# Second-layer attention loop: the q/k inverse root-mean-square moves to a ScalarE Ln/Exp seed with one VectorE Newton step, low weight parts trail by one trip, and a token store is issued later

A Trainium2 kernel in raw Bass, reviewed for correctness before it was run.

## The reference

~~~python
import numpy as np
import jax
import jax.numpy as jnp
def _softmax(x, axis=-1):
    return jax.nn.softmax(x, axis=axis)
def _gelu(x):
    return jax.nn.gelu(x, approximate=True)
def _silu(x):
    return jax.nn.silu(x)
def _sigmoid(x):
    return jax.nn.sigmoid(x)
def _layernorm(x, axis=-1, eps=1e-05):
    m = jnp.mean(x, axis=axis, keepdims=True)
    v = jnp.var(x, axis=axis, keepdims=True)
    return (x - m) / jnp.sqrt(v + eps)
def _scatter_add(tgt, idx, src, axis=0):
    return tgt.at[idx].add(src)
def _segment_sum(src, seg, n):
    return jax.ops.segment_sum(src, seg, n)
kernel_name = 'mk_adaln_ffn_d2_seqx_r8_590d56'
def setup_inputs(seed: int=0):
    np.random.seed(seed)
    _w = jnp.asarray
    def _rec_inputs():
        import jax
        import jax.numpy as jnp
        _rk = jax.random.key(seed)
        x = 7.22e-05 + 1 * jax.random.normal(jax.random.fold_in(_rk, 1), (16, 128, 256), jnp.float32)
        _lenS = 128 - jax.random.randint(jax.random.fold_in(_rk, 7), (16,), 0, max(1, 128 // 4) + 1, jnp.int32)
        _lenS2 = 128 - jax.random.randint(jax.random.fold_in(_rk, 8), (16,), 0, max(1, 128 // 4) + 1, jnp.int32)
        cond_2048 = jax.random.bernoulli(jax.random.fold_in(_rk, 11), 0.5063, (16, 256)).astype(jnp.float32)
        return (x, cond_2048)
    x, cond_2048 = _rec_inputs()
    def _L0_cond_setup():
        import jax, jax.numpy as jnp
        import numpy as np
        NH = 8
        NEG = -1e+30
        key = jax.random.key(seed)
        k1, k2, k3, k4 = jax.random.split(key, 4)
        B, D, T = (4, 128, 256)
        x = jax.random.normal(k1, (B, D, T), dtype=jnp.float32)
        mask = jax.random.randint(k2, (B, T), 0, 2).astype(jnp.float32)
        lim = float(np.sqrt(6.0 / (D + D)))
        Wq = jax.random.uniform(k3, (D, D), dtype=jnp.float32, minval=-lim, maxval=lim)
        Wo = jax.random.uniform(k4, (D, D), dtype=jnp.float32, minval=-lim, maxval=lim)
        return {'x': x, 'mask': mask, 'Wq': Wq, 'Wo': Wo}
    _L0_cond_all = _L0_cond_setup()
    _L0_cond_in = {k: v for k, v in _L0_cond_all.items() if k in ('Wq', 'Wo')}
    del _L0_cond_all
    def _L0_ffn_setup():
        import jax, jax.numpy as jnp
        import numpy as np
        HIDDEN = 256
        INTER = 688
        LUT_SIZE = 16
        def _ghost_linear(x, idx, lut):
            w = lut[idx]
            return jnp.einsum('bsh,oh->bso', x, w)
        key = jax.random.key(seed)
        k_x, k_lut, k_g, k_u, k_d = jax.random.split(key, 5)
        x = jax.random.normal(k_x, (2, 512, HIDDEN), dtype=jnp.float32)
        lut = jax.random.normal(k_lut, (LUT_SIZE,), dtype=jnp.float32) * 0.02
        gate_idx = jax.random.randint(k_g, (INTER, HIDDEN), 0, LUT_SIZE, dtype=jnp.int32)
        up_idx = jax.random.randint(k_u, (INTER, HIDDEN), 0, LUT_SIZE, dtype=jnp.int32)
        down_idx = jax.random.randint(k_d, (HIDDEN, INTER), 0, LUT_SIZE, dtype=jnp.int32)
        return {'x': x, 'lut': lut, 'gate_idx': gate_idx, 'up_idx': up_idx, 'down_idx': down_idx}
    _L0_ffn_all = _L0_ffn_setup()
    _L0_ffn_in = {k: v for k, v in _L0_ffn_all.items() if k in ('lut', 'gate_idx', 'up_idx', 'down_idx')}
    del _L0_ffn_all
    def _L1_cond_setup():
        import jax, jax.numpy as jnp
        import numpy as np
        HEADS = 16
        EPS = 1e-06
        def _rms_norm(x, g):
            xf = x.astype(jnp.float32)
            y = xf * jax.lax.rsqrt(jnp.mean(xf * xf, axis=-1, keepdims=True) + EPS)
            return y.astype(x.dtype) * g
        key = jax.random.key(seed)
        ks = jax.random.split(key, 6)
        b, n, dim, emb_dim = (4, 256, 256, 256)
        d_head = dim // HEADS
        return {'x': jax.random.normal(ks[0], (b, n, dim), jnp.float32), 'emb': jax.random.normal(ks[1], (b, 1, emb_dim), jnp.float32), 'W_emb': jax.random.normal(ks[2], (emb_dim, 2 * dim), jnp.float32) * emb_dim ** (-0.5), 'b_emb': jnp.zeros((2 * dim,), jnp.float32), 'g_norm': jnp.ones((dim,), jnp.float32), 'W_qkv': jax.random.normal(ks[3], (dim, 3 * dim), jnp.float32) * dim ** (-0.5), 'g_q': jnp.ones((d_head,), jnp.float32), 'g_k': jnp.ones((d_head,), jnp.float32), 'W_out': jax.random.normal(ks[4], (dim, dim), jnp.float32) * dim ** (-0.5)}
    _L1_cond_all = _L1_cond_setup()
    _L1_cond_in = {k: v for k, v in _L1_cond_all.items() if k in ('W_emb', 'b_emb', 'g_norm', 'W_qkv', 'g_q', 'g_k', 'W_out')}
    del _L1_cond_all
    def _L1_ffn_setup():
        import jax, jax.numpy as jnp
        import numpy as np
        D_MODEL = 256
        D_FF = 1024
        N_EXPERTS = 4
        B, S = (2, 256)
        key = jax.random.key(seed)
        ks = jax.random.split(key, 6)
        scale = 0.02
        return {'hidden_states': jax.random.normal(ks[0], (B, S, D_MODEL), dtype=jnp.float32), 'Wr': jax.random.normal(ks[1], (D_MODEL, N_EXPERTS), dtype=jnp.float32) * scale, 'br': jnp.zeros((N_EXPERTS,), dtype=jnp.float32), 'Wg': jax.random.normal(ks[2], (N_EXPERTS, D_MODEL, D_FF), dtype=jnp.float32) * scale, 'Wu': jax.random.normal(ks[3], (N_EXPERTS, D_MODEL, D_FF), dtype=jnp.float32) * scale, 'Wd': jax.random.normal(ks[4], (N_EXPERTS, D_FF, D_MODEL), dtype=jnp.float32) * scale}
    _L1_ffn_all = _L1_ffn_setup()
    _L1_ffn_in = {k: v for k, v in _L1_ffn_all.items() if k in ('Wr', 'br', 'Wg', 'Wu', 'Wd')}
    del _L1_ffn_all
    return {'x': x, 'cond_2048': cond_2048, 'L0_cond_Wq': _L0_cond_in['Wq'], 'L0_cond_Wo': _L0_cond_in['Wo'], 'L0_ffn_lut': _L0_ffn_in['lut'], 'L0_ffn_gate_idx': _L0_ffn_in['gate_idx'], 'L0_ffn_up_idx': _L0_ffn_in['up_idx'], 'L0_ffn_down_idx': _L0_ffn_in['down_idx'], 'L1_cond_W_emb': _L1_cond_in['W_emb'], 'L1_cond_b_emb': _L1_cond_in['b_emb'], 'L1_cond_g_norm': _L1_cond_in['g_norm'], 'L1_cond_W_qkv': _L1_cond_in['W_qkv'], 'L1_cond_g_q': _L1_cond_in['g_q'], 'L1_cond_g_k': _L1_cond_in['g_k'], 'L1_cond_W_out': _L1_cond_in['W_out'], 'L1_ffn_Wr': _L1_ffn_in['Wr'], 'L1_ffn_br': _L1_ffn_in['br'], 'L1_ffn_Wg': _L1_ffn_in['Wg'], 'L1_ffn_Wu': _L1_ffn_in['Wu'], 'L1_ffn_Wd': _L1_ffn_in['Wd']}
def reference(x, cond_2048, L0_cond_Wq, L0_cond_Wo, L0_ffn_lut, L0_ffn_gate_idx, L0_ffn_up_idx, L0_ffn_down_idx, L1_cond_W_emb, L1_cond_b_emb, L1_cond_g_norm, L1_cond_W_qkv, L1_cond_g_q, L1_cond_g_k, L1_cond_W_out, L1_ffn_Wr, L1_ffn_br, L1_ffn_Wg, L1_ffn_Wu, L1_ffn_Wd):
    import jax
    import jax.numpy as jnp
    def _L0_cond_ref(x, mask, Wq, Wo):
        import jax, jax.numpy as jnp
        import numpy as np
        NH = 8
        NEG = -1e+30
        B, D, T = x.shape
        dk = D // NH
        scale = 1.0 / jnp.sqrt(jnp.asarray(dk, x.dtype))
        xt = jnp.transpose(x, (0, 2, 1))
        q = xt @ Wq.T
        qh = q.reshape(B, T, NH, dk).transpose(0, 2, 1, 3)
        scores = scale * jnp.einsum('bhqd,bhkd->bhqk', qh, qh)
        cmask = mask[:, None, None, :]
        rmask = mask[:, None, :, None]
        logits = (scores * cmask + (1.0 - cmask) * NEG) * rmask
        attn = jax.nn.softmax(logits, axis=-1)
        ctx = jnp.einsum('bhqk,bhkd->bhqd', attn, qh)
        ctx = ctx.transpose(0, 2, 1, 3).reshape(B, T, D)
        out = ctx @ Wo.T
        return jnp.transpose(out, (0, 2, 1))
    def _L0_ffn_ref(x, lut, gate_idx, up_idx, down_idx):
        import jax, jax.numpy as jnp
        import numpy as np
        HIDDEN = 256
        INTER = 688
        LUT_SIZE = 16
        def _ghost_linear(x, idx, lut):
            w = lut[idx]
            return jnp.einsum('bsh,oh->bso', x, w)
        gate = _ghost_linear(x, gate_idx, lut)
        up = _ghost_linear(x, up_idx, lut)
        h = jax.nn.silu(gate) * up
        return _ghost_linear(h, down_idx, lut)
    def _L1_cond_ref(x, emb, W_emb, b_emb, g_norm, W_qkv, g_q, g_k, W_out):
        import jax, jax.numpy as jnp
        import numpy as np
        HEADS = 16
        EPS = 1e-06
        def _rms_norm(x, g):
            xf = x.astype(jnp.float32)
            y = xf * jax.lax.rsqrt(jnp.mean(xf * xf, axis=-1, keepdims=True) + EPS)
            return y.astype(x.dtype) * g
        b, n, dim = x.shape
        h = HEADS
        d = dim // h
        scale_shift = emb @ W_emb + b_emb
        scale, shift = jnp.split(scale_shift, 2, axis=-1)
        xn = _rms_norm(x, g_norm) * (1.0 + scale) + shift
        qkv = xn @ W_qkv
        qkv = qkv.reshape(b, n, 3, h, d)
        q, k, v = jnp.moveaxis(qkv, 2, 0)
        q = jnp.swapaxes(q, 1, 2)
        k = jnp.swapaxes(k, 1, 2)
        v = jnp.swapaxes(v, 1, 2)
        q = _rms_norm(q, g_q)
        k = _rms_norm(k, g_k)
        logits = jnp.einsum('bhqd,bhkd->bhqk', q, k) * d ** (-0.5)
        attn = jax.nn.softmax(logits, axis=-1)
        o = jnp.einsum('bhqk,bhkd->bhqd', attn, v)
        o = jnp.swapaxes(o, 1, 2).reshape(b, n, dim)
        return o + o @ W_out
    def _L1_ffn_ref(hidden_states, Wr, br, Wg, Wu, Wd):
        import jax, jax.numpy as jnp
        import numpy as np
        D_MODEL = 256
        D_FF = 1024
        N_EXPERTS = 4
        B, S = (2, 256)
        b, s, d = hidden_states.shape
        x = hidden_states.reshape(-1, d)
        logits = x @ Wr + br
        probs = jax.nn.softmax(logits, axis=-1)
        top_w, top_idx = jax.lax.top_k(probs, 1)
        g = jnp.einsum('td,edf->tef', x, Wg)
        u = jnp.einsum('td,edf->tef', x, Wu)
        h = jax.nn.silu(g) * u
        y = jnp.einsum('tef,efd->ted', h, Wd)
        sel = jnp.take_along_axis(y, top_idx[:, :, None], axis=1)[:, 0]
        out = sel * top_w
        return out.reshape(b, s, d)
    x = x + _L0_ffn_ref(_L0_cond_ref(x, cond_2048, L0_cond_Wq, L0_cond_Wo), L0_ffn_lut, L0_ffn_gate_idx, L0_ffn_up_idx, L0_ffn_down_idx)
    x = x + _L1_ffn_ref(_L1_cond_ref(x, cond_2048[:, None, :], L1_cond_W_emb, L1_cond_b_emb, L1_cond_g_norm, L1_cond_W_qkv, L1_cond_g_q, L1_cond_g_k, L1_cond_W_out), L1_ffn_Wr, L1_ffn_br, L1_ffn_Wg, L1_ffn_Wu, L1_ffn_Wd)
    return x
_drawn_inputs = setup_inputs
def setup_inputs(seed=0):
    import zlib
    import numpy as np
    out = dict(_drawn_inputs(seed))
    spreads = {'L1_cond_b_emb': (0.0, 0.1),
     'L1_cond_g_norm': (1.0, 0.2),
     'L1_cond_g_q': (1.0, 0.2),
     'L1_cond_g_k': (1.0, 0.2),
     'L1_ffn_br': (0.0, 0.1)}
    factors = {}
    for name, (base, spread) in spreads.items():
        noise = np.random.default_rng([zlib.crc32(name.encode()), seed]).standard_normal(out[name].shape)
        drawn = base * np.exp(spread * noise) if base else spread * noise
        out[name] = jnp.asarray(drawn.astype(out[name].dtype))
    for name, factor in factors.items():
        out[name] = (out[name] * factor).astype(out[name].dtype)
    return out
~~~

## The kernel before

This version passed the check below.

Parts that the change does not touch are left out, as marked.

~~~python
from contextlib import ExitStack
import numpy as np
import concourse.bass as bass
from concourse import mybir
F32 = mybir.dt.float32
BF16 = mybir.dt.bfloat16
I32 = mybir.dt.int32
ALU = mybir.AluOpType
ACT = mybir.ActivationFunctionType
AX = mybir.AxisListType
P = 128
B, D, T = 16, 128, 256
KT = T // P
H0, DK0 = 8, 16
PAIRS = H0 // 2
SCALE0 = DK0 ** -0.5
INTER = 688
MT = -(-INTER // P)
MLAST = INTER - (MT - 1) * P
LUT = 16
H1, DK1 = 16, 16
EPS = 1e-6
E, FF = 4, 1024
FT = FF // P
TOK = B * D
CH = 512
TPC = CH // P
SLOTS = TOK // P + E - 1
ROW = 2 * T + 1
REST = ROW - T
NEG = 1e30
PBITS = P.bit_length() - 1
GCOLS = KT * INTER
LG = 8
LPC = 512 // (2 * LG)
LCOLS = LPC * LG
LUSED = 2 * GCOLS + MT * T
LCH = -(-LUSED // LCOLS)
WCOLS = LCH * LCOLS
LHOT = LPC * P
C_ID, C_TRI, C_EV, C_SEL = 0, P, 2 * P, 2 * P + 1
HS = 32
C_ROWS = C_SEL + HS
ROW_MAX, ROW_MAX_LOW, ROW_ABSENT = 3, 7, 11
GROUP = P // HS
RSQRT = 0x5f3759df
NEWTON = 3
C_V = C_ROWS + SLOTS
C_G = C_V + 1
C_R = C_G + LG
C_T = C_R + P
C_BV = C_T + 1
C_N = C_BV + B
# ... lines 54 to 68 left out
def program(nc, x, cond, condT, consts, wqT, woT, lut, idx_all, w_emb, b_emb, g_norm, w_qkv, g_q, g_k,
            w_out, w_outT, w_r, b_r, w_all, out, tok_x, tok_r, idx_low):
    with ExitStack() as ctx:
        def sb(name, shape, dt=F32):
            return ctx.enter_context(nc.sbuf_tensor(name, shape, dt))
        def sem(name):
            return ctx.enter_context(nc.semaphore(name))
        PA, PB, PC, PD = (ctx.enter_context(nc.psum_tensor(n, [P, 1024], F32)) for n in ("PA", "PB", "PC", "PD"))
# ... lines 77 to 82 left out
        HALF = E * KT * FF
# ... lines 84 to 99 left out
        PIECE = 3 * HALF // B
        SUB = PIECE // 3
# ... lines 102 to 127 left out
        SMALL = 5248
# ... lines 129 to 191 left out
        qk = part([P, 2, H1, DK1])
        q4 = part([P, H1, 4, DK1], BF16)
        k4 = part([P, H1, 4, DK1], BF16)
        qT = part([P, 1024], BF16)
        kT = part([P, 1024], BF16)
        v1 = vu[:].rearrange("p a k h d -> p a (k h) d")
        rden1 = sb("rden1", [P, H1])
        cq1 = part([P, H1 * HS])
        cn1 = part([P, T])
        oT = part([P, KT, P])
        lg = sb("lg", [P, B, E])
        wz = sb("wz", [P, 1])
        lmx = sb("lmx", [P, B])
        oh = sb("oh", [P, B, E])
        taken = sb("taken", [P, B])
        ex = sb("ex", [P, B, E])
        es = sb("es", [P, B])
        tot = sb("tot", [P, E, B])
        run = sb("run", [P, E, B])
        cnt = sb("cnt", [P, E], I32)
        ntile = sb("ntile", [P, E])
        first = sb("first", [P, E])
        place = sb("place", [P, B, E])
        slotf = sb("slotf", [P, B])
        slot = sb("slot", [P, B], I32)
# ... lines 217 to 230 left out
        xT_hi, xT_lo = (probs[:, 3, n * T:(n + 1) * T].bitcast(BF16).rearrange("p (n t) -> p n t", n=2) for n in range(2))
        yo = probs[:, 3, 512:1024].rearrange("p (n t) -> p n t", n=2)
        S = {}
        def new(*names):
            for n in names:
                S[n] = sem("s_" + n)
        new("warm", "x", "x_mid", "x_rest", "mk0", "mk1", "present", "minus_row", "wo1", "cst", "ck", "wq", "lut", "small3", "wqkv", "idx", "idxc", "idxs", "hot0", "hot1", "hot_first0", "hot_first1", "pad", "keep", "kept", "wkept", "ones", "init", "sel", "kprep",
            "lutl", "lutw", "onehot", "lmm", "w0",
            "xm", "xs0", "xs1", "pp", "ph", "pl", "pq", "k3", "sa", "max", "mc", "mt", "q2", "st", "ex", "v", "vu", "ctx", "cq", "rd", "cn", "ct",
            "wo", "c", "ch", "cl",
            "g", "sil", "u", "hf", "hh", "hl", "dn", "x1",
            "w2a", "w2r", "w2", "emb", "gcol", "gg", "gb", "gmx",
            "ssq", "rstd", "nwx", "xr", "xt3", "xnT", "qkv", "sq", "raw", "mean", "ms", "nw", "qkn", "qg", "h4", "l4",
            "qT", "qTe", "kTe", "s3", "e3", "v1", "c3", "cq1", "rd3", "on", "oT", "t3", "te3", "lg",
            "wst00", "wst10", "wst20", "wst01", "wst11", "wst21", "wsh0", "wsh1", "wsl0", "wsl1", "wsl2",
            "rv", "r", "rx", "rp", "te", "slot", "rows", "asel", "bsel", "inv", "tokn",
            "xld0", "xld1", "res0", "res1", "tT", "th", "tl", "gu", "gs", "uu", "hm", "hT", "hTh", "hTl", "y", "yo", "so0", "so1")
        def unless_first(engine, semaphore, count):
            if not (isinstance(count, int) and count <= 0):
                engine.wait_ge(semaphore, count)
        def hot_rows(c):
            return idx_low[:, bass.ds(c * LHOT, LHOT)].unsqueeze(1).broadcast_to([LG, LUT, LHOT])
        block = ctx.enter_context(nc.Block())
        LAST = B - 1
        U = B // 2
        @block.sync
        def _(sp):
            def load_x(b, par):
                sp.dma_start(xs[:, par, :], x[bass.ds(b, 1)].rearrange("b d t -> d (b t)")).then_inc(S[f"xs{par}"], 16)
            def load_mask(b, par):
                if not (isinstance(b, int) and b < 2):
                    sp.wait_ge(S["present"], b - 1)
                sp.dma_start(mk[:, par, :], cond[bass.ds(b, 1), :].broadcast_to([P, T])).then_inc(S[f"mk{par}"], 16)
            sp.dma_start(xall[:, 0:2], x[0:2].rearrange("b d t -> d b t")).then_inc(S["x"], 16)
            load_mask(0, 0)
            sp.dma_start(wq1[:], wqT).then_inc(S["wq"], 16)
            sp.dma_start(cst[:], consts).then_inc(S["cst"], 16)
            load_mask(1, 1)
            sp.dma_start(idx, idx_all.rearrange("g (v c) -> (g v) c", v=LUT)).then_inc(S["idx"], 16)
            sp.dma_start(xall[:, 2:4], x[2:4].rearrange("b d t -> d b t")).then_inc(S["x_mid"], 16)
            load_mask(2, 0)
            load_mask(3, 1)
            sp.dma_start(wo1[:], woT).then_inc(S["wo1"], 16)
            sp.dma_start(xall[:, 4:B], x[4:B].rearrange("b d t -> d b t")).then_inc(S["x_rest"], 16)
            load_x(0, 0)
            load_x(1, 1)
            def load_next(i, par, mask=True):
                if mask:
                    load_mask(i + 3, 1 - par)
                sp.wait_ge(S["v"], i)
                load_x(i + 1, 1 - par)
            with sp.Fori(1, U - 1) as u:
                load_next(2 * u - 1, 1)
                load_next(2 * u, 0)
            load_next(LAST - 2, 1, mask=False)
            load_next(LAST - 1, 0, mask=False)
            sp.wait_ge(S["x1"], B)
            sp.wait_ge(S["pad"], 32)
            sp.dma_start(tok_r[0:TOK, 0:T].rearrange("(b p) t -> p b t", p=P), rows[:, :, T:2 * T]).then_inc(S["keep"], 16)
            def keep_tokens(b):
                sp.wait_ge(S["te3"], b + 1)
                sp.dma_start(tok_x[bass.ds(b * P, P), :], rows[:, bass.ds(b, 1), 0:T].rearrange("p b t -> p (b t)")
                             ).then_inc(S["kept"], 16)
            def weight_pieces(u, par):
                for n in range(3):
                    if not (isinstance(u, int) and u < 2):
                        sp.wait_ge(S[f"wsl{n}"], u - 1)
                    sp.dma_start(wst[:, n, par * SUB:(par + 1) * SUB], w_all[:, bass.ds(u * PIECE + n * SUB, SUB)]
                                 ).then_inc(S[f"wst{n}{par}"], 16)
            weight_pieces(0, 0)
            weight_pieces(1, 1)
            weight_pieces(2, 0)
            weight_pieces(3, 1)
            with sp.Fori(2, U) as u:
                weight_pieces(2 * u, 0)
                keep_tokens(2 * u - 4)
                weight_pieces(2 * u + 1, 1)
                keep_tokens(2 * u - 3)
            for b in range(B - 4, B):
                keep_tokens(b)
            sp.wait_ge(S["rows"], 1)
            sp.dma_start(tok_r[0:TOK, T:REST].rearrange("(b p) t -> p b t", p=P), rows[:, :, 2 * T:ROW], allow_slow_non_contiguous=True).then_inc(S["wkept"], 16)
        @block.gpsimd
        def _(pool):
            nc.gpsimd.memset(ones[:], 1.0).then_inc(S["ones"], 1)
            nc.gpsimd.memset(wz[:], 0.0).then_inc(S["ones"], 1)
            nc.gpsimd.memset(pad, 0.0).then_inc(S["ones"], 1)
            def context_parts(b):
                pool.wait_ge(S["c"], b + 1)
# ... lines 320 to 323 left out
                pool.wait_ge(S["ch"], b + 1)
                nc.gpsimd.tensor_tensor(c_lo[:, :, o], c32, c_hi[:, :, o], ALU.subtract).then_inc(S["cl"], 1)
            def projected(b, par, half):
                pool.wait_ge(S[f"mk{par}"], 16 * half + 16)
                nc.gpsimd.tensor_tensor(xm[:, par, :].unsqueeze(1), xall[:, bass.ds(b, 1), :], mk[:, par, :].unsqueeze(1),
                                        ALU.mult).then_inc(S["xm"], 1)
                nc.gpsimd.tensor_copy(present[:, par, :], mk[:, par, :]).then_inc(S["present"], 1)
            def body(i, par, half, before=True, after=True):
                if before:
                    pool.wait_ge(S["ct"], i - 1)
                if after:
                    pool.wait_ge(S["pq"], 2 * i + 2)
                    projected(i + 2, par, half)
                if before:
                    context_parts(i - 2)
            pool.wait_ge(S["x"], 16)
            projected(0, 0, 0)
            projected(1, 1, 0)
            nc.gpsimd.memset(vu[:], 1.0).then_inc(S["ones"], 1)
            pool.wait_ge(S["idx"], 16)
            nc.gpsimd.tensor_copy(idxb, idx).then_inc(S["idxc"], 1)
            pool.wait_ge(S["idxc"], 1)
            pool.dma_start(idx_low.rearrange("g (v c) -> (g v) c", v=LUT), idxb).then_inc(S["idxs"], 16)
            pool.wait_ge(S["x_mid"], 16)
            pool.wait_ge(S["pq"], 2)
            projected(2, 0, 1)
            pool.wait_ge(S["idxs"], 16)
            for c in range(2):
                pool.dma_start(spread[:, c, :], hot_rows(c)).then_inc(S[f"hot_first{c}"], 16)
            body(1, 1, 1, before=False)
            pool.wait_ge(S["x_rest"], 16)
            body(2, 0, 2)
# ... lines 356 to 370 left out
            pool.wait_ge(S["ones"], 4)
            pool.dma_start(tok_x[TOK:TOK + 1, :], pad[:, 0:T]).then_inc(S["pad"], 16)
            pool.dma_start(tok_r[TOK:TOK + 1, :], pad).then_inc(S["pad"], 16)
            pool.wait_ge(S["x1"], B)
            def weight_high(u, par):
# ... lines 376 to 394 left out
            def scatter_out(j):
                pool.wait_ge(S["yo"], j + 1)
                pool.indirect_dma_start(out, bass.IndirectOffsetOnAxis(ap=tokn[:, j:j + 1], axis=0),
                                        yo[:, j % 2, :], None, bounds_check=TOK - 1,
                                        oob_is_err=False).then_inc(S[f"so{j % 2}"], 16)
            pool.wait_ge(S["pad"], 32)
            pool.wait_ge(S["kept"], 16 * B)
            pool.wait_ge(S["tokn"], 1)
            gather_in(0)
            gather_in(1)
            pool.wait_ge(S["keep"], 16)
            pool.wait_ge(S["wkept"], 16)
            gather_rest(0)
# ... lines 408 to 418 left out
        def _(act):
            act.dma_start(ck[:], condT).then_inc(S["ck"], 16)
            act.dma_start(lutc[:, 0:1], lut).then_inc(S["lut"], 16)
            act.wait_ge(S["ones"], 2)
            nc.scalar.activation(rden[:, 0:1], wz[:], ACT.Exp).then_inc(S["warm"], 1)
            def fixed():
                act.wait_ge(S["cst"], 16)
# ... lines 426 to 430 left out
            def stacks(b, par, h):
# ... lines 432 to 437 left out
                nc.scalar.activation(ks[:, par, o].rearrange("p (n t) -> p n t", n=2), both[:, :, 1, :], ACT.Identity,
                                     bias=cst[:, C_EV:C_EV + 1]).then_inc(S["k3"], 1)
            def values(b, par):
                act.wait_ge(S["v"], b + 1)
# ... lines 442 to 445 left out
            def exps(b, c, s):
                unless_first(act, S["ctx"], b)
                act.wait_ge(S["st"], 8 * b + 2 * c + (1 - s) + 1)
                o = slice(s * 512, (s + 1) * 512)
                nc.scalar.activation(probs[:, c, o], PC[:, o], ACT.Exp, scale=SCALE0).then_inc(S["ex"], 1)
            def context_out(b):
                act.wait_ge(S["wo"], b + 1)
# ... lines 453 to 465 left out
            act.wait_ge(S["ones"], 4)
            def body(i, par, before=True, after=True, first=False):
                if before:
                    load_hot(i + 1, 1 - par)
# ... lines 470 to 507 left out
            def sum_squares(b):
# ... lines 509 to 511 left out
                nc.scalar.activation(sqx[:].unsqueeze(1), rows[:, bass.ds(b, 1), T:2 * T], ACT.Square,
                                     scale=T ** -0.5, accum_out=ssq[:, bass.ds(b, 1)]).then_inc(S["ssq"], 1)
            def gate_chunk(c, between):
                for m in range(MT):
# ... lines 516 to 527 left out
            def scaled(b):
                unless_first(act, S["xt3"], b)
                fixed()
                nc.scalar.activation(xr.unsqueeze(1), rows[:, bass.ds(b, 1), T:2 * T], ACT.Copy, scale=rstd[:, bass.ds(b, 1)]
                                     ).then_inc(S["xr"], 1)
            def modulated(b, bank=PB):
                act.wait_ge(S["xt3"], b + 1)
                unless_first(act, S["qkv"], 2 * b)
                fixed()
                for kt in range(KT):
                    nc.scalar.activation(xnT[:, kt, :], bank[:, 512 + kt * P:512 + (kt + 1) * P], ACT.Identity,
                                         scale=gcol[:, kt, bass.ds(b, 1)], bias=scol[:, kt, bass.ds(b, 1)]).then_inc(S["xnT"], 1)
            def squares(b, bank=PB):
                act.wait_ge(S["qkv"], 2 * b + 1)
                unless_first(act, S["mean"], b)
                nc.scalar.activation(sq, bank[:, 0:512], ACT.Square, scale=DK1 ** -0.5).then_inc(S["sq"], 1)
                unless_first(act, S["qkn"], 2 * b)
                nc.scalar.copy(qk_raw.rearrange("p a h d -> p (a h d)"), bank[:, 0:512]).then_inc(S["raw"], 1)
            def values1(b, par, bank=PB):
                act.wait_ge(S["qkv"], 2 * b + 2)
                if not (isinstance(b, int) and b < 2):
                    act.wait_ge(S["c3"], b - 1)
                nc.scalar.copy(v1[:, par, :, 0:DK1], bank[:, 512:512 + T].rearrange("p (h d) -> p h d", h=H1)
                               ).then_inc(S["v1"], 1)
            def high_parts(b):
                act.wait_ge(S["qg"], b + 1)
                unless_first(act, S["qT"], 2 * b)
                unless_first(act, S["l4"], 2 * b)
                nc.scalar.copy(q4[:, :, 0:2, :], qk[:, 0].unsqueeze(2).broadcast_to([P, H1, 2, DK1])).then_inc(S["h4"], 1)
                act.wait_ge(S["qkn"], 2 * b + 2)
                nc.scalar.copy(k4[:, :, 0::2, :], qk[:, 1].unsqueeze(2).broadcast_to([P, H1, 2, DK1])).then_inc(S["h4"], 1)
            def exps1(b, par, c):
                act.wait_ge(S["s3"], 2 * b + c + 1)
# ... lines 561 to 568 left out
            def result(b):
                act.wait_ge(S["t3"], b + 1)
                fixed()
                nc.scalar.copy(rows[:, bass.ds(b, 1), 0:T], PD[:, 512:512 + T].unsqueeze(1)).then_inc(S["te3"], 1)
            def totals(c):
                for t in range(TPC):
# ... lines 575 to 577 left out
            def meanwhile3(m):
                if m == 0:
                    act.wait_ge(S["gcol"], 6)
                    act.wait_ge(S["rstd"], 2 + 3 * NEWTON)
                    scaled(0)
                if m == 1:
                    modulated(0, PD)
                if m == 2:
                    squares(0, PD)
                    scaled(1)
                if m == 3:
                    values1(0, 0, PD)
                    totals(2)
                if m == 4:
                    modulated(1, PD)
            gate_chunk(0, lambda m: context_out(LAST) if m == 1 else None)
            gate_chunk(1, earlier(1))
            gate_chunk(2, earlier(2))
            gate_chunk(3, meanwhile3)
            act.wait_ge(S["gb"], 1)
            def body1(i, par, before=True, after=2):
                if before:
                    result(i - 2)
                if after:
                    squares(i + 1)
                qT_out(i)
                if after >= 2:
                    scaled(i + 2)
                exps1(i, par, 0)
                if after:
                    values1(i + 1, 1 - par)
                if after >= 2:
                    modulated(i + 2)
                exps1(i, par, 1)
                if after:
                    high_parts(i + 1)
            high_parts(0)
            body1(0, 0, before=False)
            totals(3)
            body1(1, 1, before=False)
            act.wait_ge(S["rstd"], 2 * (2 + 3 * NEWTON))
            with act.Fori(1, U - 1) as u:
                body1(2 * u, 0)
# ... lines 621 to 625 left out
            act.wait_ge(S["rx"], 1)
            nc.scalar.activation(ex[:], ex[:], ACT.Exp).then_inc(S["rx"], 1)
            def x_high(j, par):
                act.wait_ge(S["tT"], j + 1)
# ... lines 630 to 655 left out
        def _(pe):
# ... lines 657 to 666 left out
            def place(b, par, h):
# ... lines 668 to 685 left out
                ins.then_inc(S["pq"], 1)
            def project_v(b, par, half):
                pe.wait_ge(S[f"xs{par}"], 16 * (half + 1))
                unless_first(pe, S["cq"], b)
                for kt in range(KT):
# ... lines 691 to 736 left out
            def max_rows(b):
# ... lines 738 to 740 left out
                M = PD[:, 512:1024].bitcast(BF16)
# ... lines 742 to 1049 left out
        def _(dve):
# ... lines 1051 to 1106 left out
            def normalise(b, step):
# ... lines 1108 to 1119 left out
                else:
                    dve.wait_ge(S["cn"], b + 1)
                    unless_first(dve, S["wo"], b)
                    v.transpose(cT, cn).then_inc(S["ct"], 1)
            def body(i, par, half, before=True, after=True):
                if before:
                    normalise(i - 2, 0)
# ... lines 1127 to 1163 left out
            for kt in range(KT):
                v.tensor_tensor(w2[:, kt, kt * P:(kt + 1) * P], w2[:, kt, kt * P:(kt + 1) * P], ident, ALU.add
                                ).then_inc(S["w2a"], 1)
                v.tensor_tensor(w2T[:, kt, kt * P:(kt + 1) * P], w2T[:, kt, kt * P:(kt + 1) * P], ident, ALU.add
                                ).then_inc(S["w2a"], 1)
            v.tensor_tensor(gg[:], gqk[:, 0], gqk[:, 1], ALU.mult).then_inc(S["gg"], 1)
            dve.wait_ge(S["gg"], 1)
            v.tensor_reduce(gb[:], gg[:], AX.X, ALU.max, apply_absolute_value=True).then_inc(S["gmx"], 1)
            dve.wait_ge(S["gmx"], 1)
            v.tensor_scalar(gb[:], gb[:], -(DK1 ** 0.5), None, ALU.mult).then_inc(S["gb"], 1)
            for n in range(4):
                normalise(LAST, n)
            def modulation():
                dve.wait_ge(S["emb"], 1)
                for kt in range(KT):
                    v.tensor_scalar(gcol[:, kt, :], PC[:, kt * B:(kt + 1) * B], bemb[:, kt:kt + 1], 1.0, ALU.add, ALU.add
                                    ).then_inc(S["gcol"], 1)
                    v.tensor_scalar(scol[:, kt, :], PC[:, (KT + kt) * B:(KT + kt + 1) * B], bemb[:, KT + kt:KT + kt + 1], None,
                                    ALU.add).then_inc(S["gcol"], 1)
                dve.wait_ge(S["w2r"], 1)
                v.tensor_copy(w2[:, :, T:T + E], PC[:, 512:512 + KT * E].rearrange("p (k e) -> p k e", k=KT)).then_inc(S["w2"], 1)
                dve.wait_ge(S["gcol"], 4)
                for kt in range(KT):
                    v.tensor_scalar(gcol[:, kt, :], gcol[:, kt, :], gnorm[:, kt:kt + 1], None, ALU.mult).then_inc(S["gcol"], 1)
                dve.wait_ge(S["gcol"], 6)
            def hidden_chunk(c, between):
                for m in range(MT):
# ... lines 1191 to 1195 left out
                    v.tensor_tensor(hf[0:n, m % 2, :], PB[0:n, (m % 2) * 512:(m % 2 + 1) * 512], sil[0:n, m % 2, :],
                                    ALU.mult).then_inc(S["hf"], 1)
                    dve.wait_ge(S["hh"], k + 1)
                    v.tensor_tensor(h_lo[0:n, m, :], hf[0:n, m % 2, :], h_hi[0:n, m, :], ALU.subtract).then_inc(S["hl"], 1)
                    between(m)
                dve.wait_ge(S["dn"], MT * c + MT)
                for t in range(0, TPC, 2):
                    o = slice(TPC * c + t, TPC * c + t + 2)
                    v.tensor_tensor(rows[:, o, T:2 * T], PC[:, t * T:(t + 2) * T].rearrange("p (b t) -> p b t", b=2),
                                    xall[:, o, :], ALU.add).then_inc(S["x1"], 2)
            def guess(y, x):
                return v.tensor_scalar(y.bitcast(I32), x.bitcast(I32), 1, None, ALU.arith_shift_right)
            def guess_end(y):
                return v.tensor_scalar(y.bitcast(I32), y.bitcast(I32), -1.0, float(RSQRT), ALU.mult, ALU.add)
            def square(t, y):
                return v.scalar_tensor_tensor(out=t, in0=y, scalar=-0.5, in1=y, op0=ALU.mult, op1=ALU.mult)
            def times(t, x):
                return v.tensor_tensor(t, t, x, ALU.mult)
            def better(y, t):
                return v.scalar_tensor_tensor(out=y, in0=t, scalar=1.5, in1=y, op0=ALU.add, op1=ALU.mult)
            HALVES = 2 + 3 * NEWTON
            def row_scales(h, steps):
                o = slice(h * B // 2, (h + 1) * B // 2)
                for k in steps:
                    if k == 0:
                        dve.wait_ge(S["ssq"], (h + 1) * B // 2)
                        v.tensor_scalar(ssq[:, o], ssq[:, o], EPS, None, ALU.add).then_inc(S["nwx"], 1)
                        dve.wait_ge(S["nwx"], h + 1)
                        guess(rstd[:, o], ssq[:, o]).then_inc(S["rstd"], 1)
                        continue
                    dve.wait_ge(S["rstd"], h * HALVES + k)
                    if k == 1:
                        step = guess_end(rstd[:, o])
# ... lines 1229 to 1231 left out
                        step = times(newx[:, o], ssq[:, o])
                    else:
                        step = better(rstd[:, o], newx[:, o])
                    step.then_inc(S["rstd"], 1)
            def kT_out(b):
                dve.wait_ge(S["qT"], 2 * b + 2)
                unless_first(dve, S["s3"], 2 * b)
                v.tensor_copy(kT, PC[:, 512:1024].bitcast(BF16)).then_inc(S["kTe"], 1)
            STEPS = 2 + 3 * NEWTON
            def mean_squares(b):
                dve.wait_ge(S["sq"], b + 1)
                v.tensor_reduce(ms[:], sq.rearrange("p (h d) -> p h d", d=DK1), AX.X, ALU.add).then_inc(S["mean"], 1)
                dve.wait_ge(S["mean"], b + 1)
                v.tensor_scalar(ms[:], ms[:], EPS, None, ALU.add).then_inc(S["ms"], 1)
            def factors(b, k):
                if k == 0:
                    dve.wait_ge(S["ms"], b + 1)
                else:
                    dve.wait_ge(S["nw"], STEPS * b + k)
                if k == 0:
                    step = guess(rs[:], ms[:])
                elif k == 1:
                    step = guess_end(rs[:])
                elif k % 3 == 2:
                    step = square(newt[:], rs[:])
                elif k % 3 == 0:
                    step = times(newt[:], ms[:])
                else:
                    step = better(rs[:], newt[:])
                step.then_inc(S["nw"], 1)
            def scaled_qk(b):
                dve.wait_ge(S["raw"], b + 1)
                dve.wait_ge(S["nw"], STEPS * b + STEPS)
                unless_first(dve, S["h4"], 2 * b)
                unless_first(dve, S["l4"], 2 * b)
                for n in range(2):
                    v.tensor_tensor(qk[:, n], qk_raw[:, n],
                                    rs[:, n * H1:(n + 1) * H1].unsqueeze(2).broadcast_to([P, H1, DK1]), ALU.mult
                                    ).then_inc(S["qkn"], 1)
                dve.wait_ge(S["qkn"], 2 * b + 1)
                v.tensor_tensor(qk[:, 0], qk[:, 0], gg[:].unsqueeze(1).broadcast_to([P, H1, DK1]), ALU.mult
                                ).then_inc(S["qg"], 1)
            def low_parts(b):
                dve.wait_ge(S["h4"], 2 * b + 1)
                v.tensor_tensor(q4[:, :, 2:4, :], qk[:, 0].unsqueeze(2).broadcast_to([P, H1, 2, DK1]), q4[:, :, 0:2, :],
                                ALU.subtract).then_inc(S["l4"], 1)
                dve.wait_ge(S["h4"], 2 * b + 2)
                v.tensor_tensor(k4[:, :, 1::2, :], qk[:, 1].unsqueeze(2).broadcast_to([P, H1, 2, DK1]), k4[:, :, 0::2, :],
                                ALU.subtract).then_inc(S["l4"], 1)
            def contexts_by_token(b):
                dve.wait_ge(S["c3"], b + 1)
# ... lines 1283 to 1286 left out
            def quotients(b):
                dve.wait_ge(S["rd3"], b + 1)
                v.tensor_tensor(cn1.rearrange("p (n s d) -> p s n d", s=2, d=DK1),
                                cq1.rearrange("p (s n d) -> p s n d", s=2, d=HS)[:, :, :, 0:DK1],
                                rden1[:].rearrange("p (s n) -> p s n", s=2).unsqueeze(3).broadcast_to([P, 2, H1 // 2, DK1]),
                                ALU.mult).then_inc(S["on"], 1)
            def quotients_by_column(b):
                dve.wait_ge(S["on"], b + 1)
                unless_first(dve, S["t3"], b)
                v.transpose(oT.rearrange("p k t -> p (k t)"), cn1).then_inc(S["oT"], 1)
            def logits(b):
                dve.wait_ge(S["te3"], b + 1)
                v.tensor_tensor(lg[:, bass.ds(b, 1), :], PD[:, 512 + T:512 + T + E].unsqueeze(1), br[:].unsqueeze(1), ALU.add
                                ).then_inc(S["lg"], 1)
            def weight_low(u, n, par, half):
                if n == 0:
                    dve.wait_ge(S[f"wsh{par}"], 16 * half + 16)
                dve.wait_ge(S[f"wst{n}{par}"], 16 * half + 16)
                o = bass.ds(u * PIECE + n * SUB, SUB)
                v.tensor_tensor(all_lo[:, o], wst[:, n, par * SUB:(par + 1) * SUB], all_hi[:, o], ALU.subtract
                                ).then_inc(S[f"wsl{n}"], 1)
            def body1(i, par, half, results=True, before=True, after=True):
                if after:
                    mean_squares(i + 1)
                kT_out(i)
                weight_low(i, 0, par, half)
                if after:
                    factors(i + 1, 0)
                if results:
                    logits(i - 2)
                if after:
                    factors(i + 1, 1)
                if before:
                    contexts_by_token(i - 1)
                if after:
                    factors(i + 1, 2)
                if before:
                    denominators(i - 1)
                if after:
                    factors(i + 1, 3)
                if after:
                    factors(i + 1, 4)
                if before:
                    quotients(i - 1)
                if after:
                    factors(i + 1, 5)
                    factors(i + 1, 6)
                if before:
                    quotients_by_column(i - 1)
                if after:
                    factors(i + 1, 7)
                    factors(i + 1, 8)
                    factors(i + 1, 9)
                    factors(i + 1, 10)
                    scaled_qk(i + 1)
                weight_low(i, 1, par, half)
                if after:
                    low_parts(i + 1)
                weight_low(i, 2, par, half)
            def meanwhile2(m):
                if m == 4:
                    row_scales(0, range(6))
                if m == 5:
                    row_scales(0, range(6, HALVES))
            def meanwhile3(m):
                if m == 3:
                    mean_squares(0)
                    for k in range(4):
                        factors(0, k)
                if m == 4:
                    for k in range(4, STEPS):
                        factors(0, k)
                    scaled_qk(0)
            hidden_chunk(0, lambda m: modulation() if m == 0 else None)
            hidden_chunk(1, lambda m: None)
            hidden_chunk(2, meanwhile2)
            hidden_chunk(3, meanwhile3)
            low_parts(0)
            body1(0, 0, 0, results=False, before=False)
            row_scales(1, range(HALVES))
            body1(1, 1, 0, results=False)
            with dve.Fori(1, U - 1) as u:
                body1(2 * u, 0, u)
                body1(2 * u + 1, 1, u)
            body1(LAST - 1, 0, U - 1)
            body1(LAST, 1, U - 1, after=False)
            logits(LAST - 1)
            contexts_by_token(LAST)
            denominators(LAST)
            quotients(LAST)
            quotients_by_column(LAST)
            logits(LAST)
            n_r = [0]
            def done(ins):
                ins.then_inc(S["rv"], 1)
                n_r[0] += 1
                dve.wait_ge(S["rv"], n_r[0])
            dve.wait_ge(S["lg"], B)
            wide = lmx[:].unsqueeze(2).broadcast_to([P, B, E])
            done(v.tensor_reduce(lmx[:], lg[:], AX.X, ALU.max))
            v.tensor_tensor(ex[:], lg[:], wide, ALU.subtract).then_inc(S["rx"], 1)
            done(v.tensor_tensor(oh[:], lg[:], wide, ALU.is_equal))
            done(v.tensor_copy(taken[:], oh[:, :, 0]))
            for e in range(1, E):
                last = v.tensor_tensor(oh[:, :, e], oh[:, :, e], taken[:], ALU.is_gt)
                if e < E - 1:
                    done(last)
                    done(v.tensor_tensor(taken[:], oh[:, :, e], taken[:], ALU.max))
            last.then_inc(S["r"], 1)
            dve.wait_ge(S["rx"], 2)
            done(v.tensor_reduce(es[:], ex[:], AX.X, ALU.add))
            v.reciprocal(rows[:, :, 2 * T], es[:]).then_inc(S["rows"], 1)
            dve.wait_ge(S["rp"], 1)
            done(v.tensor_copy(tot[:], PB[:, 0:B * E].rearrange("p (b e) -> p e b", e=E)))
            for e in range(E):
                done(v.tensor_tensor_scan(run[:, e, :], ones[:, 0:B], tot[:, e, :], 0.0, ALU.mult, ALU.add))
            done(v.tensor_scalar(cnt[:], run[:, :, B - 1], float(P - 1), None, ALU.add))
            done(v.tensor_scalar(cnt[:], cnt[:], P.bit_length() - 1, None, ALU.arith_shift_right))
            done(v.tensor_copy(ntile[:], cnt[:]))
            done(v.memset(first[:], 0.0))
            for e in range(1, E):
                done(v.tensor_tensor(first[:, e:e + 1], first[:, e - 1:e], ntile[:, e - 1:e], ALU.add))
# ... lines 1409 to 1419 left out
            v.tensor_tensor(bsel[:, :, 0, :], eq, cst[:, C_BV:C_BV + B].unsqueeze(2).broadcast_to([P, B, SLOTS]), ALU.mult
                            ).then_inc(S["bsel"], 1)
            v.tensor_scalar(bsel[:, :, 1, :], eq, cst[:, C_T:C_T + 1], None, ALU.mult).then_inc(S["bsel"], 1)
            for h in range(2):
                o = slice(h * B // 2, (h + 1) * B // 2)
# ... lines 1425 to 1434 left out
            v.scalar_tensor_tensor(out=tokn[:], in0=PC[:, SLOTS:2 * SLOTS], scalar=float(TOK), in1=eq[:, 0, :], op0=ALU.add,
                                   op1=ALU.add).then_inc(S["tokn"], 1)
            def x_low(j, par):
                dve.wait_ge(S["th"], j + 1)
                v.tensor_tensor(xT_lo[:, par, :], PD[:, 0:T], xT_hi[:, par, :], ALU.subtract).then_inc(S["tl"], 1)
            def hidden(j):
                dve.wait_ge(S["gs"], j + 1)
                dve.wait_ge(S["uu"], j + 1)
                unless_first(dve, S["hT"], j)
                v.tensor_tensor(hh, PB[:], gs, ALU.mult).then_inc(S["hm"], 1)
            def h_low(j):
                dve.wait_ge(S["hTh"], j + 1)
                unless_first(dve, S["y"], j)
                v.tensor_tensor(hT_lo, PC[:], hT_hi, ALU.subtract).then_inc(S["hTl"], 1)
            def result(j, par, half, back):
                dve.wait_ge(S["y"], j + 1)
                dve.wait_ge(S[f"res{par}"], 16 * half + 16)
                if back:
                    dve.wait_ge(S[f"so{par}"], 16 * half)
                v.scalar_tensor_tensor(out=yo[:, par, :], in0=PD[:, 512:512 + T], scalar=xres[:, par, T:T + 1],
                                       in1=xres[:, par, 0:T], op0=ALU.mult, op1=ALU.add).then_inc(S["yo"], 1)
            x_low(0, 0)
            hidden(0)
            x_low(1, 1)
            def tile(j, par, half, back, more=True):
                h_low(j - 1)
                hidden(j)
# ... lines 1462 to 1473 left out
def kernel(x, cond_2048, L0_cond_Wq, L0_cond_Wo, L0_ffn_lut, L0_ffn_gate_idx, L0_ffn_up_idx, L0_ffn_down_idx,
# ... lines 1475 to 1485 left out
    arrays = {
        "x": x, "cond": cond_2048, "condT": np.asarray(cond_2048).T.reshape(KT, P, B).transpose(1, 0, 2),
        "consts": constants(), "wqT": np.asarray(L0_cond_Wq).T, "woT": np.asarray(L0_cond_Wo).T.reshape(2, GROUP, DK0, D).transpose(1, 0, 2, 3).reshape(D, D),
        "lut": np.tile(np.asarray(L0_ffn_lut), LG).reshape(P, 1),
# ... lines 1490 to 1501 left out
    args = [nc.dram_tensor(k, a.shape, mybir.dt.from_np(a.dtype), kind="ExternalInput").ap() for k, a in arrays.items()]
    out = nc.dram_tensor("out", (TOK, T), F32, kind="ExternalOutput").ap()
    tok_x = nc.dram_tensor("tok_x", (TOK + 1, T), F32, kind="Internal").ap()
    tok_r = nc.dram_tensor("tok_r", (TOK + 1, REST), F32, kind="Internal").ap()
    idx_low = nc.dram_tensor("idx_low", (LG, WCOLS // LG * P), BF16, kind="Internal").ap()
# ... lines 1507 to 1510 left out
~~~

## The change

VectorE is the loaded engine in the second layer's per-block loop, where each block's q/k scale took a bit-trick guess and three Newton rounds. For blocks 1 to 15, ScalarE now computes exp(-0.5·ln(ms+eps)) and VectorE refines it once, folding eps into the refinement; block 0 keeps the old path. The low-part weight subtraction for a piece runs one loop trip later, so VectorE does not stall on weights still arriving, and the last piece fills the gap after routing. The store of the residual rows is issued after the first two weight loads, so those start sooner.

~~~diff
--- before.py
+++ after.py
@@ -200,8 +200,9 @@
         cn1 = part([P, T])
         oT = part([P, KT, P])
         lg = sb("lg", [P, B, E])
         wz = sb("wz", [P, 1])
+        weps = sb("weps", [P, 1])
         lmx = sb("lmx", [P, B])
         oh = sb("oh", [P, B, E])
         taken = sb("taken", [P, B])
         ex = sb("ex", [P, B, E])
@@ -239,9 +240,9 @@
             "xm", "xs0", "xs1", "pp", "ph", "pl", "pq", "k3", "sa", "max", "mc", "mt", "q2", "st", "ex", "v", "vu", "ctx", "cq", "rd", "cn", "ct",
             "wo", "c", "ch", "cl",
             "g", "sil", "u", "hf", "hh", "hl", "dn", "x1",
             "w2a", "w2r", "w2", "emb", "gcol", "gg", "gb", "gmx",
-            "ssq", "rstd", "nwx", "xr", "xt3", "xnT", "qkv", "sq", "raw", "mean", "ms", "nw", "qkn", "qg", "h4", "l4",
+            "ssq", "rstd", "nwx", "xr", "xt3", "xnT", "qkv", "sq", "raw", "mean", "ms", "nw", "ln", "seed", "eps", "qkn", "qg", "h4", "l4",
             "qT", "qTe", "kTe", "s3", "e3", "v1", "c3", "cq1", "rd3", "on", "oT", "t3", "te3", "lg",
             "wst00", "wst10", "wst20", "wst01", "wst11", "wst21", "wsh0", "wsh1", "wsl0", "wsl1", "wsl2",
             "rv", "r", "rx", "rp", "te", "slot", "rows", "asel", "bsel", "inv", "tokn",
             "xld0", "xld1", "res0", "res1", "tT", "th", "tl", "gu", "gs", "uu", "hm", "hT", "hTh", "hTl", "y", "yo", "so0", "so1")
@@ -285,9 +286,8 @@
             load_next(LAST - 2, 1, mask=False)
             load_next(LAST - 1, 0, mask=False)
             sp.wait_ge(S["x1"], B)
             sp.wait_ge(S["pad"], 32)
-            sp.dma_start(tok_r[0:TOK, 0:T].rearrange("(b p) t -> p b t", p=P), rows[:, :, T:2 * T]).then_inc(S["keep"], 16)
             def keep_tokens(b):
                 sp.wait_ge(S["te3"], b + 1)
                 sp.dma_start(tok_x[bass.ds(b * P, P), :], rows[:, bass.ds(b, 1), 0:T].rearrange("p b t -> p (b t)")
                              ).then_inc(S["kept"], 16)
@@ -298,8 +298,9 @@
                     sp.dma_start(wst[:, n, par * SUB:(par + 1) * SUB], w_all[:, bass.ds(u * PIECE + n * SUB, SUB)]
                                  ).then_inc(S[f"wst{n}{par}"], 16)
             weight_pieces(0, 0)
             weight_pieces(1, 1)
+            sp.dma_start(tok_r[0:TOK, 0:T].rearrange("(b p) t -> p b t", p=P), rows[:, :, T:2 * T]).then_inc(S["keep"], 16)
             weight_pieces(2, 0)
             weight_pieces(3, 1)
             with sp.Fori(2, U) as u:
                 weight_pieces(2 * u, 0)
@@ -339,8 +340,9 @@
             pool.wait_ge(S["x"], 16)
             projected(0, 0, 0)
             projected(1, 1, 0)
             nc.gpsimd.memset(vu[:], 1.0).then_inc(S["ones"], 1)
+            nc.gpsimd.memset(weps[:], EPS).then_inc(S["eps"], 1)
             pool.wait_ge(S["idx"], 16)
             nc.gpsimd.tensor_copy(idxb, idx).then_inc(S["idxc"], 1)
             pool.wait_ge(S["idxc"], 1)
             pool.dma_start(idx_low.rearrange("g (v c) -> (g v) c", v=LUT), idxb).then_inc(S["idxs"], 16)
@@ -594,14 +596,24 @@
             gate_chunk(1, earlier(1))
             gate_chunk(2, earlier(2))
             gate_chunk(3, meanwhile3)
             act.wait_ge(S["gb"], 1)
+            act.wait_ge(S["eps"], 1)
+            nc.scalar.preload_act_table_set("natural_log_exp_and_others")
+            def seeds(b):
+                act.wait_ge(S["mean"], b + 1)
+                unless_first(act, S["qkn"], 2 * b)
+                nc.scalar.activation(rs[:], ms[:], ACT.Ln, bias=weps[:]).then_inc(S["ln"], 1)
+                act.wait_ge(S["ln"], b)
+                nc.scalar.activation(rs[:], rs[:], ACT.Exp, scale=-0.5).then_inc(S["seed"], 1)
             def body1(i, par, before=True, after=2):
                 if before:
                     result(i - 2)
                 if after:
                     squares(i + 1)
                 qT_out(i)
+                if after:
+                    seeds(i + 1)
                 if after >= 2:
                     scaled(i + 2)
                 exps1(i, par, 0)
                 if after:
@@ -1240,10 +1252,22 @@
             STEPS = 2 + 3 * NEWTON
             def mean_squares(b):
                 dve.wait_ge(S["sq"], b + 1)
                 v.tensor_reduce(ms[:], sq.rearrange("p (h d) -> p h d", d=DK1), AX.X, ALU.add).then_inc(S["mean"], 1)
+            def plus_eps(b):
                 dve.wait_ge(S["mean"], b + 1)
                 v.tensor_scalar(ms[:], ms[:], EPS, None, ALU.add).then_inc(S["ms"], 1)
+            def refined(b, k):
+                if k == 0:
+                    dve.wait_ge(S["seed"], b)
+                    step = square(newt[:], rs[:])
+                else:
+                    dve.wait_ge(S["nw"], STEPS + 3 * (b - 1) + k)
+                    if k == 1:
+                        step = v.scalar_tensor_tensor(out=newt[:], in0=ms[:], scalar=EPS, in1=newt[:], op0=ALU.add, op1=ALU.mult)
+                    else:
+                        step = better(rs[:], newt[:])
+                step.then_inc(S["nw"], 1)
             def factors(b, k):
                 if k == 0:
                     dve.wait_ge(S["ms"], b + 1)
                 else:
@@ -1260,9 +1284,9 @@
                     step = better(rs[:], newt[:])
                 step.then_inc(S["nw"], 1)
             def scaled_qk(b):
                 dve.wait_ge(S["raw"], b + 1)
-                dve.wait_ge(S["nw"], STEPS * b + STEPS)
+                dve.wait_ge(S["nw"], STEPS + 3 * b)
                 unless_first(dve, S["h4"], 2 * b)
                 unless_first(dve, S["l4"], 2 * b)
                 for n in range(2):
                     v.tensor_tensor(qk[:, n], qk_raw[:, n],
@@ -1304,54 +1328,45 @@
                 dve.wait_ge(S[f"wst{n}{par}"], 16 * half + 16)
                 o = bass.ds(u * PIECE + n * SUB, SUB)
                 v.tensor_tensor(all_lo[:, o], wst[:, n, par * SUB:(par + 1) * SUB], all_hi[:, o], ALU.subtract
                                 ).then_inc(S[f"wsl{n}"], 1)
-            def body1(i, par, half, results=True, before=True, after=True):
+            def body1(i, par, half, results=True, before=True, after=True, weights=True):
                 if after:
                     mean_squares(i + 1)
                 kT_out(i)
-                weight_low(i, 0, par, half)
-                if after:
-                    factors(i + 1, 0)
+                if weights:
+                    weight_low(i - 1, 0, 1 - par, half)
                 if results:
                     logits(i - 2)
-                if after:
-                    factors(i + 1, 1)
                 if before:
                     contexts_by_token(i - 1)
-                if after:
-                    factors(i + 1, 2)
-                if before:
                     denominators(i - 1)
                 if after:
-                    factors(i + 1, 3)
-                if after:
-                    factors(i + 1, 4)
+                    refined(i + 1, 0)
                 if before:
                     quotients(i - 1)
                 if after:
-                    factors(i + 1, 5)
-                    factors(i + 1, 6)
+                    refined(i + 1, 1)
                 if before:
                     quotients_by_column(i - 1)
                 if after:
-                    factors(i + 1, 7)
-                    factors(i + 1, 8)
-                    factors(i + 1, 9)
-                    factors(i + 1, 10)
+                    refined(i + 1, 2)
                     scaled_qk(i + 1)
-                weight_low(i, 1, par, half)
+                if weights:
+                    weight_low(i - 1, 1, 1 - par, half)
                 if after:
                     low_parts(i + 1)
-                weight_low(i, 2, par, half)
+                if weights:
+                    weight_low(i - 1, 2, 1 - par, half)
             def meanwhile2(m):
                 if m == 4:
                     row_scales(0, range(6))
                 if m == 5:
                     row_scales(0, range(6, HALVES))
             def meanwhile3(m):
                 if m == 3:
                     mean_squares(0)
+                    plus_eps(0)
                     for k in range(4):
                         factors(0, k)
                 if m == 4:
                     for k in range(4, STEPS):
@@ -1361,15 +1376,15 @@
             hidden_chunk(1, lambda m: None)
             hidden_chunk(2, meanwhile2)
             hidden_chunk(3, meanwhile3)
             low_parts(0)
-            body1(0, 0, 0, results=False, before=False)
+            body1(0, 0, 0, results=False, before=False, weights=False)
             row_scales(1, range(HALVES))
             body1(1, 1, 0, results=False)
             with dve.Fori(1, U - 1) as u:
-                body1(2 * u, 0, u)
+                body1(2 * u, 0, u - 1)
                 body1(2 * u + 1, 1, u)
-            body1(LAST - 1, 0, U - 1)
+            body1(LAST - 1, 0, U - 2)
             body1(LAST, 1, U - 1, after=False)
             logits(LAST - 1)
             contexts_by_token(LAST)
             denominators(LAST)
@@ -1392,8 +1407,10 @@
                 if e < E - 1:
                     done(last)
                     done(v.tensor_tensor(taken[:], oh[:, :, e], taken[:], ALU.max))
             last.then_inc(S["r"], 1)
+            for n in range(3):
+                weight_low(LAST, n, 1, U - 1)
             dve.wait_ge(S["rx"], 2)
             done(v.tensor_reduce(es[:], ex[:], AX.X, ALU.add))
             v.reciprocal(rows[:, :, 2 * T], es[:]).then_inc(S["rows"], 1)
             dve.wait_ge(S["rp"], 1)
~~~

## The check

The check is the build for the chip, then a run in the instruction-level simulator with its race detector on. The run must end, and the outputs must be finite and agree with the reference within bounds. The ways it can end:

A. it passes
B. a data race: two accesses to the same memory (SBUF, PSUM or DRAM) that nothing orders, a PSUM bank conflict among them
C. a semaphore race: a wait that different increments can meet, or an increment or clear that is not ordered with a wait and can change what the wait sees
D. deadlock or hang: instructions wait on each other for ever, whether the build finds the cycle, the simulator stops, or the run times out
E. NaN or inf turns up in an output or on the way
F. wrong values: finite, but they differ from the reference by more than the check allows
G. a read of memory that was never written or still holds another tile's data, or an access out of bounds
H. the build refuses the kernel: no space, an operand or instruction that the hardware rules do not allow, or a check of the builder such as low-precision accumulation
I. the chip stops the program with an error

## The review, before the run

**`rs`, now written by two engines.**
- ScalarE's `Ln` for block b waits `unless_first(act, S["qkn"], 2 * b)`. `scaled_qk(0..b-1)` gives exactly 2b increments, so the last read of the old `rs` is finished.
- `Exp` runs in place after `act.wait_ge(S["ln"], b)`. The first `seeds` call is b=1, so the b-th increment matches.
- VectorE reads `rs` after `dve.wait_ge(S["seed"], b)`, which has the same numbering.

**`ms`.**
- `mean_squares(b)` writes it. ScalarE reads it after `mean >= b+1`.
- VectorE reads it again in `refined(b, 1)`. The direct wait on `mean` is gone for b≥1, but the chain mean → Ln → Exp → `seed` → VectorE orders the read.
- `mean_squares(b+1)` overwrites `ms` only after `refined(b, 0)` saw `seed >= b`, hence after the Ln read. The VectorE read is complete too, by the `nw` waits.
- Block 0 gets its eps from `plus_eps(0)`, placed before `factors(0, 0)`.

**`nw` counts.** Block 0 gives STEPS = 11.
- Block 1: step 0 makes 12, step 1 waits 11+0+1 = 12 and makes 13, step 2 waits 13 and makes 14. `scaled_qk(1)` waits 11+3 = 14.
- Block 2: step 1 waits 11+3+1 = 15, which step 0 has just reached.
- `scaled_qk(0)` waits 11. `newt` is reused only after these waits.

**Weight pieces.** Piece k belongs to parity k%2 and half k//2.
- `body1(1, 1, 0)` handles piece 0, parity 0, half 0.
- `body1(2u, 0, u-1)` handles piece 2u-1, parity 1, half u-1. `body1(2u+1, 1, u)` handles piece 2u, parity 0, half u.
- Trip 14 passes U-2 = 6 for piece 13; trip 15 passes 7 for piece 14. The tail takes piece 15 with parity 1, half 7.
- Each `wsl{n}` still ends at 16. A `wst` slot is reloaded only after `wsl{n} >= u-1`, so `wst00` and its siblings never have two loads competing for one wait.

**Late last piece.** It follows `last.then_inc(S["r"], 1)` and precedes `rows` and `tokn`.
- The gathers wait for `tokn`, so none of them starts before the last piece is done.
- The expert phase depends on later VectorE signals. Of the compute work, only the routing matmuls and the `ex` exponential can overlap it.
- It adds nothing to `rv`, so `n_r` stays right.

**Deadlock.**
- ScalarE's `seeds(i+1)` needs `mean_squares(i+1)`, first in VectorE's trip i, which needs `squares(i+1)`, earlier in ScalarE's trip i.
- VectorE's `refined(i+1, 0)` comes after `kT_out(i)`, and `qT_out(i)` depends on the same transposes.
- PE must already deliver those before it needs `oT` of block i-1, because VectorE waited for them in that order before.
- SP's load of piece k needs low piece k-2, now in trip k-1; VectorE needs piece k in trip k+1. There is no cycle.

**Moved store.** It still follows `x1 >= B` and `pad >= 32`. The gather side still waits `keep`. Columns T:2T of `rows` are not written meanwhile.

**Numerics.** The Trainium skill's page "ScalarE: Activation LUTs" gives exp a 400-ULP budget, about 2.4e-5 relative. One Newton step squares that, to roughly 1e-9. `(ms + EPS) * newt` then `(newt + 1.5) * rs` is the right step. ms+eps is positive, so Ln is finite.

**Operands and resources.** `weps` is written by GpSimd and awaited through `eps`. Three more semaphores make about 150, below the 256 on the core, of which some are reserved. `weps` costs one column of SBUF. No PSUM access is reordered against another.

**Least trust:** `nc.scalar.preload_act_table_set("natural_log_exp_and_others")`. It is the one builder call among those the change adds with no other use in view. The same skill page lists that set as holding both exp and ln, and common functions as filler in every set. The hidden `weight_high` waits and the SBUF headroom are other things not visible.

A 86%, B 3%, C 2%, D 2%, E 1%, F 2%, G 1%, H 3%, I 0%.

Forecast: A.

## The result

The version passed the check. It also gave the right result on a Trainium2 chip.

## An earlier try

An earlier version of this change failed with a data race:

~~~text
RaceCondition: Single-core race (core 0)
WRITE(wst) without proper synchronization with prior op READ(wst) that updates s_pad to 32, but this WRITE only waited on s_pad >= 0. Both are SDMA packets (numbered per (queue, engine) ring, over the whole run, in the order their producers registered them): prior is packets on SWDGE queue 0 (qPoolDynamic) engines 0 (#14 on engine 0); current is packets on HWDGE queue of SP (qSPDynamicHW) engines 0,1,2,3,4,5,6,7,8,9,10,11,12,13,14,15 (#41 on engine 0): different DMA queues, and nothing but a waited semaphore orders packets across queues. Remedy: wait the earlier DMA's semaphore before issuing  [cut]
Prior Instruction I-402 :  PL DMACopy out=[dt.float32@tok_r_set+526336:[[1, 1], [1, 257]]] in=[dt.float32@wst_set+2048:[[3072, 1], [1, 257]]] queue=qPoolDynamic mode=Copy oob_is_err=True cce_op=AluOpType.bypass single_packet=False ant_dge_precooked=False  update:S[s_pad]+=16
[cut]
~~~

From that version to this one:

~~~diff
--- before.py
+++ after.py
@@ -280,31 +280,31 @@
                     load_mask(i + 3, 1 - par)
                 sp.wait_ge(S["v"], i)
                 load_x(i + 1, 1 - par)
             with sp.Fori(1, U - 1) as u:
                 load_next(2 * u - 1, 1)
                 load_next(2 * u, 0)
             load_next(LAST - 2, 1, mask=False)
             load_next(LAST - 1, 0, mask=False)
             sp.wait_ge(S["x1"], B)
+            sp.wait_ge(S["pad"], 32)
             def keep_tokens(b):
                 sp.wait_ge(S["te3"], b + 1)
                 sp.dma_start(tok_x[bass.ds(b * P, P), :], rows[:, bass.ds(b, 1), 0:T].rearrange("p b t -> p (b t)")
                              ).then_inc(S["kept"], 16)
             def weight_pieces(u, par):
                 for n in range(3):
                     if not (isinstance(u, int) and u < 2):
                         sp.wait_ge(S[f"wsl{n}"], u - 1)
                     sp.dma_start(wst[:, n, par * SUB:(par + 1) * SUB], w_all[:, bass.ds(u * PIECE + n * SUB, SUB)]
                                  ).then_inc(S[f"wst{n}{par}"], 16)
             weight_pieces(0, 0)
             weight_pieces(1, 1)
-            sp.wait_ge(S["pad"], 32)
             sp.dma_start(tok_r[0:TOK, 0:T].rearrange("(b p) t -> p b t", p=P), rows[:, :, T:2 * T]).then_inc(S["keep"], 16)
             weight_pieces(2, 0)
             weight_pieces(3, 1)
             with sp.Fori(2, U) as u:
                 weight_pieces(2 * u, 0)
                 keep_tokens(2 * u - 4)
                 weight_pieces(2 * u + 1, 1)
                 keep_tokens(2 * u - 3)
             for b in range(B - 4, B):
~~~

## Which parts matter

Each of these was run through the same check:

- the change without its part at lines 289 to 343 (from `sp.dma_start(tok_r[0:TOK, 0:T].rearrange("(b p) t -> p b t", p=P), row`) of the kernel before: deadlocked ("DeadlockException: Deadlock detected! / simulate(): machine quiescent with 47 timeline(s) still parked — deadlock: /   core 0 I-1228: parked on SemWait { wait: SyncWait { sync_type: semaphore, id: 191, ant_name: Some("s_eps"), wait_mode: sem_ge_imm, wait_value: Some(1), wait_reg: None }, receive_overhead_ns: 8 }")

## Why

**The scratch under the weight loads.** The earlier try decides this place. Its race report gives the source of the Pool copy into `tok_r` as `wst_set+2048:[[3072, 1], [1, 257]]`. So `pad` lies inside `wst`.

With E, KT, FF and B as printed, SUB is 512. A `wst` row of 3072 is therefore three pieces of two halves, and element 2048 is the start of `wst[:, 2, 0:512]`. `weight_pieces(0, 0)` writes that slice at n = 2.

The first two trips of `weight_pieces` wait for no `wsl`. Only an earlier wait on SP can hold them behind the pad copies. In the version that passed, `sp.wait_ge(S["pad"], 32)` stands before `weight_pieces(0, 0)`, and only the store into `tok_r` moved later.

In the earlier try the wait had moved along with the store, and the load raced with the pad copy. The store writes rows 0 to TOK-1 of `tok_r` and the pad copy writes row TOK. By the lines printed, the wait protects the weight loads and the store does not need it.

**The eps column.** ScalarE waits `act.wait_ge(S["eps"], 1)` after `gate_chunk(3, meanwhile3)`. Its source is the GpSimd `memset(weps[:], EPS)`, early in that engine's stream. With the part at lines 289 to 343 left out, that memset is gone and the run parked on `s_eps` for ever. This is a missing increment, not a cycle. It says nothing on where the store should stand.

**`rs` passes between two engines.**
- `Ln` of block b waits for `qkn` to reach 2b. That covers both multiplies of `scaled_qk(b - 1)`, the last readers of the old `rs`.
- `Exp` waits for `ln` at b, and VectorE waits for `seed` at b.
- Both numberings start at b = 1, because block 0 keeps the old path.
- ScalarE has already waited for `qkn` at 2b in `high_parts(b - 1)`, earlier in its stream, so by the lines printed this wait repeats an order that already holds.

**`ms`.** `mean_squares(b + 1)` comes after VectorE has seen `seed` at b, so `Ln` has read `ms`. `scaled_qk(b)` has waited for `nw` at STEPS + 3b, so `refined(b, 1)` has read it too.

**`nw`.** Block 0 leaves it at 11. Block 1 takes it through 12, 13 and 14, and `scaled_qk(1)` waits for 14.

**Weights one trip later.**
- Trip i handles piece i-1 with parity 1 - par. `body1(2 * u, 0, u - 1)` reaches piece 2u-1, whose half is u-1.
- Trips 1 to 15 cover pieces 0 to 14, and the tail covers piece 15, so each `wsl` ends at 16.
- Had the even trip kept `u`, VectorE's low part for piece 2u-1 would wait for the load of piece 2u+1. SP issues that load only once `wsl` reaches 2u, and the 2u-th increment is that same low part. That would be a deadlock (not run).

**Numerics.** The seed goes through one Newton step with `(ms + EPS)`, the same argument that `Ln` saw through `bias=weps[:]`. A relative error e becomes about 1.5e², so a seed error of a few parts in 100,000 falls below fp32 rounding.

**Not settled.** `weight_high`, the bodies of the gathers and most of the PE stream are left out. The printed lines put the gathers behind `tokn`, which VectorE issues after the last piece; the rest of the order against that piece rests on the pass. No run isolates the new weight schedule or the seed.

## On a chip

The Trainium skill's page "ScalarE: Activation LUTs" says that a function missing from the active table set raises no fault and writes wrong, smooth-looking values, and that this is normally prevented by a pass of the compiler back end, which puts a load before every activation that needs one. Here the chip also gave the right result. Nothing shown says how large the seed's error was before the Newton step.

## The review in hindsight

The forecast was right. What carried it was counting: `qkn` at 2b before `Ln`, `nw` at 11 + 3b, and the parity and half of every weight piece, including 6 for trip 14 and the tail piece.

One step was thinner than it looked. On the moved store the review says "It still follows `x1 >= B` and `pad >= 32`", as if the pad wait belonged to the store. The earlier try shows that it guards the first weight loads, because `pad` lies in `wst`. The review's `wst` checks cover reloads after `wsl` and the gathers' place after the last piece; it never asks what held that memory before pieces 0 and 1. The allocation of `pad` is left out, so the overlap could not be read off. The visible hint was that the first two pieces have no wait of their own and lean on the waits printed above them.

The numerics count only exp's budget and leave out the error of `Ln`. They also take 400 ULP at its small end, since it can be up to about 4.8e-5. The skill pages shown give no budget for `Ln`; the passing runs bear the conclusion out.

Naming the table preload as the least trusted line did no harm, though an earlier version had failed over the wait beside the moved store.

## What to carry to other kernels

When a DMA is moved past others on its queue, check what each wait in front of it protects. A wait written next to one transfer may be the only thing that keeps a later transfer off scratch memory in the same buffer, so it must stay ahead of the first write there. For every new semaphore, find the instruction that raises it: leaving out the part that held the only increment ended in a deadlock.
